# A change to a kernel

A Trainium2 kernel in raw Bass. Each change is traced through the code before it is run; then its result is given, and at the end why.

## The inputs

The reference program's inputs, by name, type and shape:

~~~text
x: float32 [4, 512, 512]
ctx_512: float32 [4, 1601, 128]
L0_attn_wq: float32 [512, 512]
L0_attn_wk: float32 [512, 256]
L0_attn_wv: float32 [512, 256]
L0_attn_wo: float32 [512, 512]
L0_xattn_Wq: float32 [512, 512]
L0_xattn_Wkv_expand: float32 [1024, 128]
L0_xattn_Wout: float32 [512, 512]
L0_ffn_weight1: bfloat16 [1408, 512]
L0_ffn_weight2: bfloat16 [1408, 512]
L0_ffn_weight3: bfloat16 [512, 1408]
~~~

## The kernel

This version passes the check below. Parts that the changes do not touch are left out, as marked.

~~~python
from contextlib import ExitStack
import concourse.bass as bass
from concourse import mybir
F32, F32R, BF16, I32 = mybir.dt.float32, mybir.dt.float32r, mybir.dt.bfloat16, mybir.dt.int32
ALU = mybir.AluOpType
ACT = mybir.ActivationFunctionType
AX = mybir.AxisListType
P = 128
B, S, D = 4, 512, 512
NH, HD = 16, 32
NP = NH // 2
KT = D // P
TT = S // P
L = 128
FF = 1408
FT = FF // P
SCALE = float(HD) ** -0.5
# ... lines 18 to 25 left out
class Chain:
    def __init__(self, eng, sem, base=0):
        self.eng, self.sem, self.base, self.n = eng, sem, base, 0
# ... lines 29 to 32 left out
    def need(self, n=None):
        self.eng.wait_ge(self.sem, self.base + (self.n if n is None else n))
def nf4_stage(nc, w_nat, wq_dram, w_self, xt_dram, wh, wl, xin, xh, xl):
    W, NB, E = 3, FF * D // 64, FF * D // P
# ... lines 37 to 40 left out
    GW = W * E // NG
    GB, GK = GW // 512, GW // 64
    NT = len(NF4_UPTO)
    RING = 5
    HT = GW // P // 2
    MAGIC = 12582912.0
    assert NT % RING == 0 and NG % 2 == 1 and W * E % NG == 0
    flat = nc.dram_tensor("nf4_scalers", (W, NB), BF16).ap()
    flatq = nc.dram_tensor("nf4_scalers_q", (W, NB), BF16).ap()
    ctx = ExitStack()
    with ctx:
        def sb(name, shape, dt):
            return ctx.enter_context(nc.sbuf_tensor(f"nf4_{name}", shape, dt))
        def sem(name):
            return ctx.enter_context(nc.semaphore(f"nf4_{name}"))
        nat = sb("nat", [P, W * E], BF16)
        scal = sb("scal", [P, W * C], BF16)
        rec = sb("rec", [P, W * C], F32)
        dqn = sb("dqn", [P, W * C], BF16)
        tot = sb("tot", [P, W], F32)
        onesq = sb("ones", [P, P], F32)
        ident = sb("ident", [P, P], BF16)
        mean = sb("mean", [P, W], BF16)
        meanf = sb("meanf", [P, W], F32)
        sc = sb("sc", [SB, W, SPB, 64], BF16)
        cen = sb("cen", [SB, W, SPB, 64], BF16)
        amax = sb("amax", [SB, W, SPB], BF16)
        ramax = sb("ramax", [SB, W, SPB], F32)
        qf = sb("qf", [SB, W, SPB], BF16)
        rqf = sb("rqf", [SB, W, SPB], F32)
        qs = sb("qs", [SB, W, SPB, 64], BF16)
        qr = sb("qr", [SB, W, SPB, 64], F32)
        dq = sb("dq", [SB, W, SPB, 64], BF16)
# ... lines 74 to 77 left out
        ws = sb("w_self", [P, KT, wh.shape[2]], F32)
        acc = ctx.enter_context(nc.psum_tensor("nf4_acc", [P, 2, GB * 512], F32))
        tp = ctx.enter_context(nc.psum_tensor("nf4_tp", [P, 2, 512], F32))
        nat_in = [sem(f"nat_in{w}") for w in range(W)]
# ... lines 82 to 85 left out
        ws_in, hi_ok, lo_ok = sem("w_self_in"), sem("w_hi_ok"), sem("w_lo_ok")
# ... lines 87 to 104 left out
        def blocks(t, g):
            at = g * GK
            v = t[:, at:at + GK] if isinstance(g, int) else t[:, bass.ds(at, GK)]
            return v[:, :, None].broadcast_to([P, GK, 64])
        @block.sync
        def _(sp):
            for w in range(W):
                sp.dma_start(nat[:, E * w:E * w + E], w_nat[w]).then_inc(nat_in[w], 16)
            for w in range(W):
                sp.wait_ge(scal_ok, w + 1)
                sp.dma_start(flat_rows(flat, w), by_row(scal, w)).then_inc(flat_out, 16)
            sp.wait_ge(flat_out, 16 * W)
# ... lines 117 to 119 left out
            sp.wait_ge(dq_ok, W)
            sp.dma_start(flatq.rearrange("w (p s k) -> p w s k", p=SB, s=SPB), dq[:, :, :, :]).then_inc(flatq_out, 16)
            sp.wait_ge(flatq_out, 16)
            for w in range(W):
# ... lines 124 to 126 left out
            def stage(g, parity, before):
                sp.wait_ge(tp_free, g * 2 + 4)
                at = g * GW
                sp.dma_start(wq_dram[:, at:at + GW] if isinstance(g, int) else wq_dram[:, bass.ds(at, GW)],
# ... lines 131 to 136 left out
        def _(pool):
# ... lines 138 to 143 left out
            def divide(g, parity):
                at = g * GW
                v = nat[:, at:at + GW] if isinstance(g, int) else nat[:, bass.ds(at, GW)]
# ... lines 147 to 151 left out
            for kt in range(KT):
                pool.wait_ge(hi_ok, kt + 1)
                pool.tensor_tensor(wl[:, kt, :], ws[:, kt, :], wh[:, kt, :].bitcast(F32), ALU.subtract).then_inc(lo_ok, 1)
            pool.wait_ge(lo_ok, KT)
# ... lines 156 to 166 left out
        def _(pe):
            pe.wait_ge(const_ok, 2)
            pe.wait_ge(tot_ok, 1)
            nc.tensor.matmul(tp[:, 0, 0:W], onesq[:, :], tot[:, :], start=True, stop=True).then_inc(sum_ok, 1)
            pe.sem_inc(step_used, RING)
            pe.sem_inc(tp_full, 4)
            def transposes(g, parity):
                pe.wait_ge(round_ok, g + 3)
                for h in range(2):
                    pe.wait_ge(tp_free, g * 2 + (h + 1))
                    for j in range(HT):
                        at = P * (HT * h + j)
                        last = nc.tensor.transpose(tp[:, h, :].bitcast(BF16)[:, P * j:P * j + P],
                                                   wr[:, parity, at:at + P], ident[:, :])
                    last.then_inc(tp_full, 1)
            def stage(g, parity, before, first=False):
                for k in range(NT):
# ... lines 184 to 186 left out
                    for b in range(GB):
                        at = slice(512 * b, 512 * b + 512)
                        last = nc.tensor.matmul(acc[:, parity, at], ident[:, :], steps[:, k % RING, at],
                                                start=k == 0, stop=k == NT - 1)
                    last.then_inc(step_used, 1)
# ... lines 192 to 197 left out
        def _(act):
# ... lines 199 to 206 left out
            for kt in range(KT):
# ... lines 208 to 213 left out
        def _(dve):
            V = nc.vector
            ch = Chain(dve, seq)
            for w in range(W):
                dve.wait_ge(nat_in[w], 16)
                V.tensor_reduce(scal[:, cols(w)], nat[:, E * w:E * w + E].rearrange("p (c k) -> p c k", k=64),
                                AX.X, ALU.max, apply_absolute_value=True).then_inc(scal_ok, 1)
            dve.wait_ge(scal_ok, W)
            V.reduce_sum(tot[:, :], scal[:, :].rearrange("p (w c) -> p w c", w=W), AX.X).then_inc(tot_ok, 1)
            V.reciprocal(rec[:, :], scal[:, :]).then_inc(rec_ok, 1)
            def round_trip(g, parity):
                dve.wait_ge(dqn_in, 16 * W)
# ... lines 226 to 241 left out
            ch.tick(V.tensor_scalar(mean[:, :], tp[:, 0, 0:W], 1.0 / NB, None, ALU.mult))
# ... lines 243 to 246 left out
            for w in range(W):
                ch.tick(V.tensor_scalar(cen[:, w], sc[:, w], meanf[0:SB, w:w + 1], None, ALU.subtract))
            ch.need()
            ch.tick(V.tensor_reduce(amax[:, :, :], cen[:, :, :, :], AX.X, ALU.max, apply_absolute_value=True))
# ... lines 251 to 256 left out
            for w in range(W):
# ... lines 258 to 263 left out
            for w in range(W):
                ch.tick(V.tensor_tensor(dq[:, w], qr[:, w], rqf[:, w, :, None].broadcast_to([SB, SPB, 64]), ALU.mult))
            ch.need()
            for w in range(W):
# ... lines 268 to 272 left out
def attention_stage(nc, tag, cross, weights, x_dram, xt_dram, ctx_dram, rope_dram, out_dram):
    NQ = KT
    NK = 4 if cross else 2
    DV = 512 if cross else 256
    WW = 1024 if cross else 1536
    NS = 5 if cross else 4
    LEAD = 2
    SLOTS = 4
    KS = 2 if cross else 1
    STK = 16 * (6 + 3 * KS)
    PW = 1536 if cross else 2048
    VU = DV * TT // 1024
# ... lines 285 to 289 left out
        wv_at, wo_at = (lambda kt: (kt, 768)), (lambda g: (g, 1024))
    KC = 1 if cross else KT
    NEXT = {2: ["x0", "x1"], 3: ["q0"], 4: ["k0"], 5: ["k1"], 6: ["q1"]} if cross else \
        {2: ["q0"], 3: ["k0"], 4: ["q1"]}
    RAW = [what for p in sorted(NEXT) for what in NEXT[p]]
    VALUES = [f"v{u}" for u in range(VU)]
# ... lines 296 to 308 stand in the diff
            return m * ST_PER + (ST_PRO + (ST_BATCH if more else ST_LAST).index(what) + 1)
# ... lines 310 to 323 stand in the diff
    with ctx:
        def sb(name, shape, dt):
            return ctx.enter_context(nc.sbuf_tensor(f"{tag}_{name}", shape, dt))
        def sem(name):
            return ctx.enter_context(nc.semaphore(f"{tag}_{name}"))
        if cross:
            wh = sb("w_hi", [P, NS, WW], F32R)
            wl = sb("w_lo", [P, NS, WW], F32R)
            xh = sb("x_hi", [P, KT, S], F32R)
            xl = sb("x_lo", [P, KT, S], F32R)
# ... lines 334 to 345 left out
            rtab = sb("rope_tab", [P, 2, S], F32)
        qh = sb("q_hi", [P, NQ, S], F32R)
        ql = sb("q_lo", [P, NQ, S], F32R)
        kh = sb("k_hi", [P, NK, S], F32R)
        kl = sb("k_lo", [P, NK, S], F32R)
        vv = sb("v", [P, TT, DV], F32)
# ... lines 352 to 358 stand in the diff
        pvr = sb("pv_raw", [P, 2, S], F32)
        sumT = sb("sum_T", [P, S], F32)
        rcp = sb("rcp", [P, 16], F32)
        rcpT = sb("rcp_T", [P, S], F32)
        oh = sb("o_hi", [P, NQ, S], F32R)
        ol = sb("o_lo", [P, NQ, S], F32R)
# ... lines 365 to 370 left out
        ones = sb("ones", [P, HD], F32)
        sco = ctx.enter_context(nc.psum_tensor(f"{tag}_scores", [P, 2, 512], F32))
        stt = ctx.enter_context(nc.psum_tensor(f"{tag}_scores_T", [P, 2, 1024], F32))
        pv = ctx.enter_context(nc.psum_tensor(f"{tag}_pv", [P, 2, 512], F32))
        w_in = [sem(f"w_in{s}") for s in range(KT + 2)] if cross else []
        w_hi_ok, w_lo_ok = sem("w_hi_ok"), sem("w_lo_ok")
# ... lines 377 to 379 left out
        c_in, c_split = sem("c_in"), sem("c_split")
        cut = sem("cut")
        swapped, turned, summed = sem("swapped"), sem("raw_cos"), sem("rope_sum")
        hi_ok, o_hi = sem("raw_hi_ok"), sem("o_hi_ok")
        stk = [sem(f"stack_in{s}") for s in range(SLOTS)]
        mro = [sem(f"mrow_in{s}") for s in range(SLOTS)]
# ... lines 386 to 392 stand in the diff
        CONSTS = 5 if cross else 3
        block = ctx.enter_context(nc.Block())
        def loop(eng, body):
            with eng.Fori(0, B - 1) as n:
                body(n, True)
            body(B - 1, False)
# ... lines 399 to 407 stand in the diff
            for i in range(PARTS):
                if i == PARTS - 1:
                    sp.wait_ge(w_in[i - 1], 16)
                sp.dma_start(part_buffer(i), weight_part(weights.rearrange("s p c -> p s c"), i)).then_inc(w_in[i], 16)
            if not cross:
                sp.dma_start(rtab[:, :, :], rope_dram).then_inc(tab_in, 16)
            def load_stacks(m, p, free=None):
                s = p % SLOTS
                tiles = ("q0" if p < 4 else "q1", "k1" if cross and p >= 4 else "k0")
                count = cut_count(m, max(tiles, key=RAW.index))
                if free is not None:
                    sp.wait_ge(st_full, free)
                    sp.sem_inc(slots_free, 1)
                for lo in range(2):
                    if lo:
                        sp.wait_ge(cut, count)
                    elif cross:
                        sp.wait_ge(st_free, st_count(m, max(tiles, key=RAW.index)))
                    else:
                        sp.wait_ge(hi_ok, count)
                    for r in range(2):
                        at = 64 * (p % 2) + HD * r
                        for row, src in ((64, ql),) if lo else ((0, qh), (32, qh)):
                            sp.dma_start(qst[row:row + HD, s, r, :].bitcast(F32),
                                         src[at:at + HD, p // 2, :].bitcast(F32)).then_inc(stk[s], 16)
                    for r in range(KS):
                        at, g = (64 * (p % 2) + HD * r, p // 2) if cross else (HD * (p % 4), p // 4)
                        for row, src in ((32, kl),) if lo else ((0, kh), (64, kh)):
                            sp.dma_start(kst[row:row + HD, s, r, :].bitcast(F32),
                                         src[at:at + HD, g, :].bitcast(F32)).then_inc(stk[s], 16)
            def step(m, p, more):
                if p + SLOTS < NP or more:
                    load_stacks(*((m, p + SLOTS) if p + SLOTS < NP else (m + 1, p + SLOTS - NP)),
                                st_count(m, ("exp", p, 1, 1), more))
# ... lines 442 to 446 left out
            for p in range(SLOTS):
                load_stacks(0, p)
            for p in EARLY:
                step(0, p, True)
            sp.sem_inc(y_out, 32)
            def body(n, more):
                for p in LATE:
                    step(n, p, more)
                if more:
                    for p in EARLY:
                        step(n + 1, p, True)
                store(n)
            loop(sp, body)
            sp.wait_ge(y_out, 32 * B + 32)
        @block.gpsimd
        def _(pool):
# ... lines 463 to 467 left out
            def load_context(m, free=None):
                if free is not None:
# ... lines 470 to 506 left out
            def rotate(m, what):
# ... lines 508 to 511 left out
                pool.wait_ge(st_free, st_count(m, what))
# ... lines 513 to 520 left out
            def lo_of_o(m, g):
                pool.wait_ge(o_hi, m * NQ + (g + 1))
# ... lines 523 to 532 left out
                pool.dma_start(y[:, :, :], x_dram[n].rearrange("(t p) d -> p t d", p=P)).then_inc(res_in, 16)
            def body(n, more):
                if more and cross:
                    load_x(n + 1)
                    load_context(n + 1, (c_split, n + 1))
                if more and not cross:
                    load_turned(n + 1)
# ... lines 540 to 545 stand in the diff
                        lo_of_o(n, p // 2 - 1)
                    if more and not cross:
                        for what in NEXT.get(p, []):
                            rotate(n + 1, what)
                lo_of_o(n, NQ - 1)
            loop(pool, body)
        @block.tensor
        def _(pe):
            T = nc.tensor
            def body(n, more, first=False):
                sc_base = 0 if first else SC_PRO
                st_base = 0 if first else ST_PRO
                nsc, nst = [0], [0]
                def sc_bank():
                    i = nsc[0]
                    nsc[0] += 1
                    if not first or i >= 2:
                        pe.wait_ge(sc_free, n * SC_PER + (sc_base + i - 1))
                    return sco[:, (sc_base + i) % 2, :]
                def st_bank():
                    i = nst[0]
                    nst[0] += 1
                    if not first or i >= 2:
                        pe.wait_ge(st_free, n * ST_PER + (st_base + i - 1))
                    return stt[:, (st_base + i) % 2, :]
                def products(out, a_hi, a_lo, b_hi, b_lo, start, stop):
                    T.matmul(out, a_hi, b_hi, start=start, stop=False)
                    T.matmul(out, a_hi, b_lo, start=False, stop=False)
                    return T.matmul(out, a_lo, b_hi, start=False, stop=stop)
                def maxima(m, p, units):
                    s = p % SLOTS
                    if 0 in units:
                        pe.wait_ge(stk[s], m * (2 * STK) + STK * (p // SLOTS + 1))
                    for u in units:
                        r, t = u // TT, u % TT
                        width = max(256, P * (t + 1)) if cross else S
                        bank = sc_bank()
                        last = T.matmul(bank[:, 0:width], qst[0:96, s, r, P * t:P * t + P],
                                        kst[0:96, s, r if cross else 0, 0:width], start=True, stop=not cross)
                        if cross:
                            last = T.matmul(bank[:, P * t:P * t + P], ident16[:, :], cmask[:, :], start=False, stop=True)
                        last.then_inc(sc_full, 1)
                def turn_maxima(m, p):
                    bank = sc_bank()
# ... lines 590 to 596 stand in the diff
                    for i in range(2):
                        t = 2 * h + i
                        q0, at = ((0, 0), (128, 512), (256, 0), (256, 256))[t] if cross else (0, 512 * i)
                        last = T.matmul(bank[:, at:at + S - q0], kst[0:98, s, r if cross else 0, P * t:P * t + P],
                                        qst[0:98, s, r, q0:S], start=True, stop=not cross)
                        if cross:
                            at += P if t == 3 else 0
                            last = T.matmul(bank[:, at:at + P], cmask[:, :], ident16[:, :], start=False, stop=True)
# ... lines 605 to 624 stand in the diff
                    for i in range(2):
                        for kt in range(KT):
                            c = 512 * i + P * kt
                            last = T.transpose(bank[:, c:c + P], xin[:, 2 * h + i, P * kt:P * kt + P], ident[:, :])
                    last.then_inc(st_full, 1)
                def project(m, what):
                    g0, of_context = 2 * int(what[1]), cross and what[0] == "k"
                    bank = st_bank()
                    if of_context:
                        pe.wait_ge(c_split, m + 1)
                    elif cross:
# ... lines 636 to 638 left out
                    kc = KC if what[0] == "k" else KT
                    for i in range(2):
                        for kt in range(kc):
                            s, c = (wk_at if what[0] == "k" else wq_at)(kt, g0 + i)
                            a_hi, a_lo = (chi[:, :], clo[:, :]) if of_context else (xh[:, kt, :], xl[:, kt, :])
                            last = products(bank[:, 512 * i:512 * i + 512], wh[:, s, c:c + P], wl[:, s, c:c + P],
                                            a_hi, a_lo, kt == 0, kt == kc - 1)
                    last.then_inc(st_full, 1)
                def project_values(m):
                    if cross:
                        pe.wait_ge(c_split, m + 1)
                    for u in range(VU):
                        bank = st_bank()
                        for i in range(TT // VU):
                            t = (TT // VU) * u + i
                            for kt in range(KC):
# ... lines 655 to 657 left out
                                last = products(bank[:, DV * i:DV * i + DV], a_hi, a_lo, wh[:, s, c:c + DV],
                                                wl[:, s, c:c + DV], kt == 0, kt == KC - 1)
                        last.then_inc(st_full, 1)
                def project_out(m):
                    for t0 in range(0, TT, 2):
                        banks = [sc_bank(), sc_bank()]
                        for gs in (range(NQ - 1), (NQ - 1,)):
                            pe.wait_ge(o_ok, m * NQ + gs[-1] + 1)
                            for i in range(2):
                                c = P * (t0 + i)
                                for g in gs:
                                    s, w0 = wo_at(g)
                                    last = products(banks[i], oh[:, g, c:c + P], ol[:, g, c:c + P], wh[:, s, w0:w0 + D],
                                                    wl[:, s, w0:w0 + D], g == 0, g == NQ - 1)
                                if gs[-1] == NQ - 1:
                                    last.then_inc(sc_full, 1)
                def make(m, what):
                    if what[0] == "x":
                        turn_x(m, int(what[1]))
                    else:
                        project(m, what)
                def step(m, p, ahead):
                    back = (m, p - 1) if p > 0 else None if first else (m - 1, NP - 1)
                    if first and p == 0:
# ... lines 682 to 701 stand in the diff
                if first:
                    pe.wait_ge(const_ok, 1)
                    for what in RAW:
                        if cross and what == "q0":
                            pe.wait_ge(w_hi_ok, PARTS - 1)
                            pe.wait_ge(w_lo_ok, PARTS - 1)
                        make(0, what)
                    pe.wait_ge(const_ok, CONSTS)
                    if cross:
                        pe.wait_ge(w_lo_ok, PARTS)
                    maxima(0, 0, range(8))
                    turn_maxima(0, 0)
                    maxima(0, 1, range(8))
                    for p in EARLY:
                        step(0, p, False if p + LEAD >= NP else True)
                    assert (nsc[0], nst[0]) == (SC_PRO, ST_PRO), (nsc, nst)
                    return
                for p in LATE:
                    step(n, p, more)
                if more:
                    for p in EARLY:
# ... lines 723 to 729 stand in the diff
            loop(pe, body)
        @block.scalar
        def _(act):
            def hi_of_weights(i):
                act.wait_ge(w_in[i], 16)
                nc.scalar.activation(weight_part(wh, i), part_buffer(i), ACT.Copy).then_inc(w_hi_ok, 1)
            for i in range(PARTS - 1):
                hi_of_weights(i)
            def body(n, more, first=False):
                nst = [0]
                def full():
                    i = nst[0]
                    nst[0] += 1
                    act.wait_ge(st_full, n * ST_PER + ((0 if first else ST_PRO) + i + 1))
                    return stt[:, ((0 if first else ST_PRO) + i) % 2, :]
                def evacuate(m, what):
                    bank = full()
                    if what[0] == "x":
                        for i in range(2):
                            t = 2 * int(what[1]) + i
                            nc.scalar.activation(xh[:, :, P * t:P * t + P],
                                                 bank[:, 512 * i:512 * i + 512].rearrange("p (k c) -> p k c", c=P), ACT.Copy)
                    if cross and what[0] != "x":
                        hi, g0 = qh if what[0] == "q" else kh, 2 * int(what[1])
                        if not first:
                            for s in range(SLOTS):
                                act.wait_ge(stk[s], (m - 1) * (2 * STK) + STK * (g0 // 2 + 1))
                        nc.scalar.activation(hi[:, g0:g0 + 2, :], bank.rearrange("p (a c) -> p a c", a=2), ACT.Copy)
# ... lines 758 to 763 left out
                    nc.scalar.activation(raw[:, :], bank, ACT.Copy).then_inc(st_free, 1)
                def values(m):
                    for u in range(VU):
                        bank = full()
                        if u == 0 and not first:
                            act.wait_ge(pv_done, m * NP)
                        k = TT // VU
# ... lines 771 to 808 stand in the diff
                            evacuate(m + 1, what)
                if first:
                    if not cross:
                        act.sem_inc(x_hi, 2)
                    for what in RAW:
                        evacuate(0, what)
                        if what == "x1":
                            hi_of_weights(PARTS - 1)
                    load_maxima(0, 0)
                    if cross:
                        act.wait_ge(w_lo_ok, PARTS)
                    nc.scalar.activation(pvr[:, 0, 0:HD], ones[:, :], ACT.Copy).then_inc(pv_free, 1)
                    for p in EARLY:
                        step(0, p, True)
                    return
                for p in LATE:
                    step(n, p, more)
                if more:
                    for p in EARLY:
                        step(n + 1, p, True)
                else:
                    copy_weighed(n, NQ - 1)
# ... lines 831 to 833 left out
        def _(dve):
            V = nc.vector
            def body(n, more, first=False, base=0):
                ch = Chain(dve, seq, base)
                nsc = [0]
                def full():
                    i = nsc[0]
                    nsc[0] += 1
                    dve.wait_ge(sc_full, n * SC_PER + ((0 if first else SC_PRO) + i + 1))
                    return sco[:, ((0 if first else SC_PRO) + i) % 2, :]
                def lo_of_weights(i):
                    dve.wait_ge(w_hi_ok, i + 1)
                    V.tensor_tensor(weight_part(wl, i), part_buffer(i), weight_part(wh, i).bitcast(F32),
                                    ALU.subtract).then_inc(w_lo_ok, 1)
# ... lines 848 to 852 left out
                def cut_raw(m, what):
                    dve.wait_ge(st_free, st_count(m, what))
# ... lines 855 to 865 left out
                def swap_waits(m, what):
                    dve.wait_ge(st_free, st_count(m, what))
# ... lines 868 to 872 left out
                def rotate_first(what):
# ... lines 874 to 877 left out
                    dve.wait_ge(st_free, st_count(0, what))
# ... lines 879 to 890 left out
                    V.tensor_copy(hi[:, 2 * int(what[1]):2 * int(what[1]) + 2, :], rsum[:, :, :]).then_inc(hi_ok, 1)
                def hi_of_raw(m, what):
                    g0 = 2 * int(what[1])
                    hi = qh if what[0] == "q" else kh
                    dve.wait_ge(summed, cut_count(m, what))
                    if not first:
# ... lines 897 to 908 stand in the diff
                    hi = mparts[:, p % 2, 0:8]
                    ch.tick(V.tensor_scalar(hi, mx[:, p % 2, :], -1.0, None, ALU.mult))
                    ch.need()
                    V.scalar_tensor_tensor(mparts[:, p % 2, 8:16], mx[:, p % 2, :], -1.0, hi.bitcast(F32),
                                           ALU.mult, ALU.subtract).then_inc(m_ok, 1)
                def rows(m, p):
                    bank = full()
                    if not (isinstance(m, int) and m == 0 and p < 2):
                        q = (p - 2) % NP
                        dve.wait_ge(mro[q % SLOTS], (m if p >= 2 else m - 1) * 64 + 32 * (q // SLOTS + 1))
                    V.tensor_copy(mrow[:, p % 2, :], bank[0:16, 0:P]).then_inc(sc_free, 1)
                def normalise(m, g):
                    dve.wait_ge(pv_free, m * NQ + (g + 2))
# ... lines 922 to 933 left out
                def add_residual(m):
                    dve.wait_ge(res_in, m * 16 + 16)
                    for t in range(TT):
                        bank = full()
                        V.tensor_tensor(y[:, t, :], bank, y[:, t, :], ALU.add).then_inc(sc_free, 1)
                        dve.wait_ge(sc_free, n * SC_PER + (SC_PRO + nsc[0]))
# ... lines 940 to 942 left out
                def layer_norm(ts):
# ... lines 944 to 946 left out
                    for t in ts:
                        last = V.tensor_scalar(y[:, t, :], y[:, t, :], mv[:, t, 0:1], nwt[:, 1, t:t + 1],
                                               ALU.subtract, ALU.mult)
                        if t < ts[-1]:
                            ch.tick(last)
                        else:
                            last.then_inc(ln_ok if t == TT - 1 else ln_half, 1)
                def step(m, p, ahead):
                    turn = (m, p + 1) if p + 1 < NP else (m + 1, 0) if ahead else None
# ... lines 956 to 961 stand in the diff
                        swap(m + 1, what)
# ... lines 963 to 970 stand in the diff
                        cut_raw(m + 1, "x0")
                    if p in (2, 4, 6):
                        normalise(m, p // 2 - 1)
                    if p == 0 and not first:
                        normalise(m - 1, NQ - 1)
                        add_residual(m - 1)
                    if p == 1 and not first:
                        layer_norm(range(TT // 2, TT))
                    if ahead:
                        if cross and p == 3:
                            split_context(m + 1)
                if first:
                    for i in range(PARTS - 1):
                        lo_of_weights(i)
                    if cross:
                        split_context(0)
                    for what in RAW:
                        if cross:
                            cut_raw(0, what)
                            if what == "x1":
# ... lines 991 to 999 stand in the diff
                for p in LATE:
                    step(n, p, more)
                if more:
                    for p in EARLY:
                        step(n + 1, p, True)
                else:
                    normalise(n, NQ - 1)
# ... lines 1007 to 1011 left out
            with dve.Fori(0, B - 1) as n:
                used = body(n, True, base=n * SEQ_PER + start)
                assert used == SEQ_PER, used
            body(B - 1, False, base=(B - 1) * SEQ_PER + start)
# ... lines 1016 to 1036 left out
def ffn_stage(nc, wq_dram, x_dram, out_dram):
    E = FF * KT
    TURN = 4
# ... lines 1040 to 1043 left out
    with ctx:
        def sb(name, shape, dt):
            return ctx.enter_context(nc.sbuf_tensor(f"ffn_{name}", shape, dt))
        def sem(name):
            return ctx.enter_context(nc.semaphore(f"ffn_{name}"))
# ... lines 1049 to 1051 left out
        w3 = sb("w3", [P, FT, KT, P], F32R)
        xin = sb("x_in", [P, TT, D], F32)
        xraw = sb("x_turned", [P, KT, S], F32)
        xh = sb("x_hi", [P, KT, S], F32R)
        xl = sb("x_lo", [P, KT, S], F32R)
# ... lines 1057 to 1068 left out
        py = ctx.enter_context(nc.psum_tensor("ffn_py", [P, TT, 512], F32))
# ... lines 1070 to 1080 left out
        def columns(w, part):
            cut_at = P * KT * FIRST
            return slice(E * w, E * w + cut_at) if part == 0 else slice(E * w + cut_at, E * w + E)
        A_PRO, B_PRO = len(A_TURNS), len(B_TURNS)
# ... lines 1085 to 1088 left out
        def loop(eng, body):
            with eng.Fori(0, B - 1) as n:
                body(n, True)
            body(B - 1, False)
        @block.sync
        def _(sp):
            sp.dma_start(xin[:, :, :], x_dram[0].rearrange("(t p) d -> p t d", p=P)).then_inc(x_in, 16)
            for part in range(2):
                if part == 1:
                    sp.wait_ge(x_in, 16)
                for w in range(2):
                    at = columns(w, part)
                    sp.dma_start(wb[:, at], wq_dram[:, at]).then_inc(w_in[2 * part + w], 16)
# ... lines 1102 to 1115 left out
            sp.wait_ge(y_out, 16 * B + 16)
# ... lines 1117 to 1123 left out
        def _(pe):
            T = nc.tensor
# ... lines 1126 to 1133 left out
            def turn(m, n, first):
                pe.wait_ge(x_in, m * 16 + 16)
                for kt in range(KT):
                    a = kt in A_TURNS
                    at = 0 if first else TURN + 1
                    bank = a_bank(n, at + kt, first) if a else b_bank(n, at + kt - A_PRO, first)
                    for t in range(TT):
                        last = T.transpose(bank[:, P * t:P * t + P], xin[:, t, P * kt:P * kt + P], ident[:, :])
                    last.then_inc(a_full if a else b_full, 1)
            def hidden(w, bank, f, full):
                i = 0
                for kt in range(KT):
                    for x in (xh, xl):
                        last = T.matmul(bank, w[:, P * (KT * f + kt):P * (KT * f + kt) + P], x[:, kt, :],
                                        start=i == 0, stop=i == 2 * KT - 1)
                        i += 1
                last.then_inc(full, 1)
            def contribute(n, f):
# ... lines 1152 to 1155 left out
                for t in range(TT):
                    for i, part in enumerate((hhi, hlo)):
                        last = T.matmul(py[:, t, :], part[:, f % 2, P * t:P * t + P], w3[:, f].rearrange("p t c -> p (t c)"),
                                        start=f == 0 and i == 0, stop=f == FT - 1 and i == 1)
                last.then_inc(y_done, 1)
            pe.wait_ge(const_ok, 1)
            turn(0, 0, True)
            pe.wait_ge(w_ok, 2)
            def body(n, more):
                pe.wait_ge(x_hi_ok, n + 1)
                pe.wait_ge(x_lo_ok, n + 1)
                for f in range(FT):
# ... lines 1168 to 1171 left out
                    if more and f == TURN:
                        turn(n + 1, n, False)
# ... lines 1174 to 1178 left out
        def _(act):
            A = nc.scalar
            def turned(n, at, first):
                for j, kt in enumerate(A_TURNS):
                    act.wait_ge(a_full, n * A_USES + ((0 if first else A_PRO) + at + j + 1))
                    A.activation(xraw[:, kt, :], pa[:, ((0 if first else A_PRO) + at + j) % 2, :],
# ... lines 1185 to 1193 left out
            A.activation(w3[:, :, :, :], wb[:, 2 * E:3 * E].rearrange("p (t f c) -> p f t c", t=KT, f=FT), ACT.Copy).then_inc(w_ok2, 1)
# ... lines 1195 to 1207 left out
        def _(dve):
            V = nc.vector
            def turned(n, at, first):
                dve.wait_ge(b_full, n * B_USES + ((0 if first else B_PRO) + at + 1))
                V.tensor_copy(xraw[:, 3, :], pb[:, ((0 if first else B_PRO) + at) % 2, :]).then_inc(b_free, 1)
# ... lines 1213 to 1217 left out
            for part in range(2):
                for w in range(2):
                    at, to = columns(w, part), columns(0, part)
                    dve.wait_ge(w_in[2 * part + w], 16)
                    V.tensor_copy(wd[w][:, to], wb[:, at]).then_inc(w_ok, 1)
# ... lines 1223 to 1234 left out
            def normalise(ch):
                reciprocal_sqrt(V, ch, mv[:, :, 1], nwt, nwi)
                for t in range(TT):
                    last = V.tensor_scalar(y[:, t, :], y[:, t, :], mv[:, t, 0:1], nwt[:, 1, t:t + 1],
                                           ALU.subtract, ALU.mult)
                    last.then_inc(ln_ok if t == TT - 1 else seq, 1)
# ... lines 1241 to 1273 left out
            with dve.Fori(0, B - 1) as n:
                used = body(n, True, n * SEQ_PER + start)
                assert used == SEQ_PER, used
            body(B - 1, False, (B - 1) * SEQ_PER + start)
def build(nc, x, xt, ctx_t, w_self, w_cross, rope, w_nat, out):
    x1 = nc.dram_tensor("x_after_self", (B, S, D), F32).ap()
    x2 = nc.dram_tensor("x_after_cross", (B, S, D), F32).ap()
    wq = nc.dram_tensor("w_nf4", (P, 3 * FF * KT), BF16).ap()
    with ExitStack() as ctx:
        made = [ctx.enter_context(nc.sbuf_tensor(name, [P, KT, width], dt)) for name, width, dt in (
# ... lines 1284 to 1289 left out
def _rope_tables():
    import numpy as np
    inv = (1.0 / 10000.0 ** (np.arange(0, HD, 2, dtype=np.float32) / np.float32(HD))).astype(np.float32)
    ang = np.arange(S, dtype=np.float32)[:, None] * inv[None, :]
    c, s = np.cos(ang).astype(np.float32).T, np.sin(ang).astype(np.float32).T
    cos, sin = np.repeat(c, 2, axis=0), np.repeat(s, 2, axis=0)
    sin[0::2] *= -1.0
    tab = np.stack([np.tile(cos, (P // HD, 1)), np.tile(sin, (P // HD, 1))], axis=1)
# ... lines 1298 to 1323 left out
        args.append(nc.dram_tensor(name, a.shape, mybir.dt.from_np(a.dtype), kind="ExternalInput").ap())
# ... lines 1325 to 1328 left out
~~~

## The check

Each version is built for the chip and then run in the instruction-level simulator with its race detector on. The run must end, and the outputs must be finite and agree with the reference within bounds. A version can fail by a data race, a semaphore race, a deadlock, NaN or inf, wrong values, a read of memory that it has not written, or a refusal by the build. The simulator fills memory that was never written with NaN and refuses most reads of bytes that still belong to an earlier tile.

## Change 1, to the kernel above

~~~diff
--- before.py
+++ after.py
@@ -296,13 +296,20 @@
     ROT = 2
     EARLY, LATE = range(ROT), range(ROT, NP)
     def exps(p):
-        return [("exp", p, r, h) for r in range(2) for h in range(2)]
+        return [("exp", p, h, r) for h in range(2) for r in range(2)]
     TAIL = exps(0) + VALUES + exps(1)
     ST_FIRST = RAW + TAIL
     ST_LAST = [u for p in LATE for u in exps(p)]
     ST_BATCH = [u for p in LATE for u in exps(p) + NEXT.get(p, [])] + TAIL
     ST_PRO, ST_PER = len(ST_FIRST), len(ST_BATCH)
-    SC_PRO, SC_PER = 9 * (LEAD + ROT) - 1, NP * 9 + TT
+    TURNED = [("max", 0), ("max", 1), ("rows",)] + [("max", u) for u in range(2, 8)]
+    def banks_of(p):
+        return [(what[0], (p + (1 if what[0] == "rows" else LEAD)) % NP) for what in TURNED]
+    SC_TAIL = banks_of(0) + [("out", t) for t in range(TT)] + banks_of(1)
+    SC_FIRST = [("max", 0)] * 8 + [("rows", 0)] + [("max", 1)] * 8 + banks_of(0) + banks_of(1)
+    SC_BATCH = [u for p in LATE for u in banks_of(p)] + SC_TAIL
+    SC_LAST = [u for p in LATE for u in banks_of(p) if p + (1 if u[0] == "rows" else LEAD) < NP]
+    SC_PRO, SC_PER = len(SC_FIRST), len(SC_BATCH)
     assert ST_PER % 2 == 0 and SC_PER % 2 == 0
     def st_count(m, what, more=True):
         if isinstance(what, tuple) and what[1] >= ROT:
@@ -310,14 +317,13 @@
         if isinstance(m, int) and m == 0:
             return ST_FIRST.index(what) + 1
         return m * ST_PER + (ST_PRO - ST_PER + ST_BATCH.index(what) + 1)
-    def rows_count(m, p):
-        step = p - 1
-        if step >= ROT:
-            return m * SC_PER + (SC_PRO + 9 * (step - ROT) + 1)
+    def rows_count(m, p, more):
+        at = (SC_BATCH if more else SC_LAST).index(("rows", p)) + 1
+        if p > ROT:
+            return m * SC_PER + (SC_PRO + at)
         if isinstance(m, int) and m == 0:
-            return 8 + 1 if p == 0 else 8 * LEAD + 2 + 9 * step
-        at = 9 * (NP - 1 - ROT) if p == 0 else 9 * (NP - ROT + step) + (TT if step > 0 else 0)
-        return m * SC_PER + (SC_PRO - SC_PER + at + 1)
+            return SC_FIRST.index(("rows", p)) + 1
+        return m * SC_PER + (SC_PRO - SC_PER + at)
     def cut_count(m, what):
         return m * len(RAW) + (RAW.index(what) + 1)
     ctx = ExitStack()
@@ -352,7 +358,7 @@
         raw = sb("raw", [P, 1024], F32)
         qst = sb("q_stack", [P, SLOTS, 2, S], F32R)
         kst = sb("k_stack", [P, SLOTS, KS, S], F32R)
-        pt = sb("probs", [P, 2, 2, PW], F32)
+        pt = sb("probs", [P, 2, PW], F32)
         mx = sb("mx", [P, 2, 8], F32)
         mparts = sb("m_parts", [P, 2, 16], F32R)
         mrow = sb("m_rows", [16, 2, P], F32R)
@@ -386,7 +392,7 @@
         sc_full, sc_free = sem("sc_full"), sem("sc_free")
         st_full, st_free = sem("st_full"), sem("st_free")
         m_ok = sem("m_ok")
-        pv_done, pv_free = sem("pv_done"), sem("pv_free")
+        pv_half, pv_done, pv_free = sem("pv_half"), sem("pv_done"), sem("pv_free")
         ln_half = sem("ln_half")
         o_ok, res_in, ln_ok, y_out = sem("o_ok"), sem("res_in"), sem("ln_ok"), sem("y_out")
         seq, pseq = sem("seq"), sem("pool_seq")
@@ -399,9 +405,10 @@
         def weight_part(t, i):
             return t[:, KT:KT + 1, :] if i == 0 else t[:, i - 1:i, 0:512] if i <= KT else t[:, 0:KT, 512:1024]
         def part_buffer(i):
-            at, slices, width = (0, 1, WW) if i == 0 else (WW + 512 * (i - 1), 1 if i <= KT else KT, 512)
-            v = pt[:, :, :, :].rearrange("p a b c -> p (a b c)")
-            return v[:, at:at + slices * width].rearrange("p (s c) -> p s c", s=slices)
+            if i > KT:
+                return y[:, :, :]
+            at, width = (0, WW) if i == 0 else (WW + 512 * (i - 1), 512)
+            return pt[:, :, :].rearrange("p a b -> p (a b)")[:, at:at + width].rearrange("p (s c) -> p s c", s=1)
         PARTS = KT + 2 if cross else 0
         @block.sync
         def _(sp):
@@ -540,6 +547,8 @@
                     lo_of_x(n + 1)
                 pool.wait_ge(const_ok, CONSTS)
                 pool.wait_ge(y_out, n * 32 + 32)
+                if cross:
+                    pool.wait_ge(w_lo_ok, PARTS)
                 load_residual(n)
                 for p in LATE:
                     if p % 2 == 0:
@@ -590,7 +599,7 @@
                     pe.wait_ge(m_ok, m * NP + (p + 1))
                     T.transpose(bank[0:16, 0:P], mparts[:, p % 2, :].bitcast(F32), ident[:, :]).then_inc(sc_full, 1)
                 def scores(m, p, u):
-                    s, r, h = p % SLOTS, u // 2, u % 2
+                    s, h, r = p % SLOTS, u // 2, u % 2
                     if u == 0:
                         pe.wait_ge(mro[s], m * 64 + 32 * (p // SLOTS + 1))
                     bank = st_bank()
@@ -605,20 +614,21 @@
                     last.then_inc(st_full, 1)
                 def weigh(m, p, t):
                     if t == 0:
-                        what = VALUES[-1] if p == 0 else ("exp", p, 1, 1)
-                        pe.wait_ge(st_free, st_count(m, what, more))
+                        pe.wait_ge(st_free, st_count(m, VALUES[-1] if p == 0 else ("exp", p, 0, 1), more))
                         if p % 2 == 0:
                             pe.wait_ge(pv_free, m * NQ + (p // 2 + 1))
+                    if t == 2:
+                        pe.wait_ge(st_free, st_count(m, ("exp", p, 1, 1), more))
                     q0, at = ((0, 0), (128, 512), (256, 1024), (384, 1408))[t] if cross else (0, 512 * t)
                     for sums in range(2):
                         for r in range(2):
                             c = HD * ((2 * p + r) if cross else p)
                             j = 2 * ((p + sums) % 2) + r
                             lhs = ones[:, :] if sums else vv[:, t, c:c + HD]
-                            last = T.matmul(pv[HD * j:HD * j + HD, sums, q0:S], lhs, pt[:, p % 2, r, at:at + S - q0],
+                            last = T.matmul(pv[HD * j:HD * j + HD, sums, q0:S], lhs, pt[:, r, at:at + S - q0],
                                             start=(t == 0), stop=(t == TT - 1))
-                    if t == TT - 1:
-                        last.then_inc(pv_done, 1)
+                    if t % 2:
+                        last.then_inc(pv_half if t == 1 else pv_done, 1)
                 def turn_x(m, h):
                     bank = st_bank()
                     pe.wait_ge(x_in, m * 16 + 16)
@@ -682,20 +692,28 @@
                         back = None
                     turn = (m, p + 1) if p + 1 < NP else (m + 1, 0) if ahead else None
                     fore = (m, p + LEAD) if p + LEAD < NP else (m + 1, p + LEAD - NP) if ahead else None
-                    for unit in "S0 W0 R0 S1 M0 W1 S2 M1 M2 W2 M3 S3 M4 M5 W3 M6 M7".split():
-                        kind, u = unit[0], int(unit[1])
-                        if kind == "S":
-                            scores(m, p, u)
-                        elif kind == "W" and back:
-                            weigh(*back, u)
-                        elif kind == "R" and turn:
-                            turn_maxima(*turn)
-                        elif kind == "M" and fore:
-                            maxima(*fore, (u,))
+                    def run(units):
+                        for unit in units.split():
+                            kind, u = unit[0], int(unit[1])
+                            if kind == "S":
+                                scores(m, p, u)
+                            elif kind == "B" and back:
+                                weigh(*back, u)
+                            elif kind == "W":
+                                weigh(m, p, u)
+                            elif kind == "R" and turn:
+                                turn_maxima(*turn)
+                            elif kind == "M" and fore:
+                                maxima(*fore, (u,))
+                    run("S0 M0 S1 M1 R0 B2 B3 M2 M3 S2 M4 S3 M5")
                     if p == 0:
+                        run("M6 M7")
                         project_values(m)
                         if not first:
                             project_out(m - 1)
+                        run("W0 W1")
+                    else:
+                        run("W0 W1 M6 M7")
                     if ahead:
                         for what in NEXT.get(p, []):
                             make(m + 1, what)
@@ -723,7 +741,7 @@
                         step(n + 1, p, True)
                     assert (nsc[0], nst[0]) == (SC_PER, ST_PER), (nsc, nst)
                 else:
-                    for t in range(TT):
+                    for t in range(2, TT):
                         weigh(n, NP - 1, t)
                     project_out(n)
             body(0, True, first=True)
@@ -771,38 +789,39 @@
                         nc.scalar.activation(vv[:, k * u:k * u + k, :].rearrange("p a c -> p (a c)"), bank,
                                              ACT.Copy).then_inc(st_free, 1)
                 def load_maxima(m, p):
-                    act.wait_ge(sc_free, rows_count(m, p))
+                    act.wait_ge(sc_free, rows_count(m, p, more))
                     for part in range(2):
                         act.dma_start(qst[96 + part:97 + part, p % SLOTS].rearrange("o r (t c) -> o (r t) c", c=P).bitcast(F32),
                                       mrow[8 * part:8 * part + 8, p % 2, :].bitcast(F32)).then_inc(mro[p % SLOTS], 16)
                 def hi_of_x(m, h):
                     act.wait_ge(x_in, m * 16)
                     nc.scalar.activation(xh[:, 2 * h:2 * h + 2, :], xin[:, 2 * h:2 * h + 2, :], ACT.Copy).then_inc(x_hi, 1)
-                def exponentials(m, p, ahead):
-                    for r in range(2):
-                        for h in range(2):
-                            bank = full()
-                            if r == 0 and h == 0 and not (first and p < 2):
-                                act.wait_ge(pv_done, m * NP + (p - 1))
-                            w = (896, 512)[h] if cross else 1024
-                            nc.scalar.activation(pt[:, p % 2, r, 1024 * h:1024 * h + w], bank[:, 0:w], ACT.Exp,
-                                                 scale=SCALE).then_inc(st_free, 1)
-                            if not cross and p == 2 and ahead and r == 0:
-                                hi_of_x(m + 1, h)
-                        if r == 0 and (p + 1 < NP or ahead):
-                            load_maxima(*((m, p + 1) if p + 1 < NP else (m + 1, 0)))
+                def exponential(m, p, h, r):
+                    bank = full()
+                    if r == 0 and not (first and p == 0):
+                        act.wait_ge(pv_done if h else pv_half, m * NP + p)
+                    w = (896, 512)[h] if cross else 1024
+                    nc.scalar.activation(pt[:, r, 1024 * h:1024 * h + w], bank[:, 0:w], ACT.Exp,
+                                         scale=SCALE).then_inc(st_free, 1)
                 def copy_weighed(m, g):
                     act.wait_ge(pv_done, m * NP + (2 * g + 2))
                     if not (isinstance(m, int) and m == 0 and g == 0):
                         act.wait_ge(o_ok, m * NQ + g)
                     nc.scalar.activation(pvr[:, :, :], pv[:, :, :], ACT.Copy).then_inc(pv_free, 1)
                 def step(m, p, ahead):
-                    exponentials(m, p, ahead)
+                    for r in range(2):
+                        exponential(m, p, 0, r)
                     if p in (2, 4, 6):
                         copy_weighed(m, p // 2 - 1)
+                    if p == 0 and not first:
+                        copy_weighed(m - 1, NQ - 1)
+                    if p + 1 < NP or ahead:
+                        load_maxima(*((m, p + 1) if p + 1 < NP else (m + 1, 0)))
+                    for r in range(2):
+                        exponential(m, p, 1, r)
+                        if not cross and p == 2 and ahead:
+                            hi_of_x(m + 1, r)
                     if p == 0:
-                        if not first:
-                            copy_weighed(m - 1, NQ - 1)
                         values(m)
                     if ahead:
                         for what in NEXT.get(p, []):
@@ -897,12 +916,11 @@
                         for s in range(SLOTS):
                             dve.wait_ge(stk[s], (m - 1) * (2 * STK) + STK * ((1 if what == "k0" else g0 // 2) + 1))
                     V.tensor_copy(hi[:, g0:g0 + 2, :], rsum[:, :, :]).then_inc(hi_ok, 1)
-                def maxima(p):
-                    for r in range(2):
-                        for t in range(TT):
-                            bank = full()
-                            out = mx[:, p % 2, 4 * r + t:4 * r + t + 1]
-                            V.reduce_max(out, bank[:, 0:P * (t + 1)] if cross else bank, AX.X).then_inc(sc_free, 1)
+                def maxima(p, units):
+                    for u in units:
+                        t = u % TT
+                        bank = full()
+                        V.reduce_max(mx[:, p % 2, u:u + 1], bank[:, 0:P * (t + 1)] if cross else bank, AX.X).then_inc(sc_free, 1)
                     return nsc[0]
                 def cut_maxima(p, uses):
                     dve.wait_ge(sc_free, n * SC_PER + ((0 if first else SC_PRO) + uses))
@@ -956,6 +974,9 @@
                     rotated = [] if cross or not ahead else NEXT.get(p - 1, [])
                     for what in rotated:
                         swap_waits(m + 1, what)
+                    fore = (p + LEAD) % NP if p + LEAD < NP or ahead else None
+                    if fore is not None:
+                        maxima(fore, range(2))
                     if turn:
                         rows(*turn)
                     for what in rotated:
@@ -963,8 +984,8 @@
                     for what in NEXT.get(p - 1, []) if cross and ahead else ():
                         if what != "x0":
                             cut_raw(m + 1, what)
-                    if p + LEAD < NP or ahead:
-                        cut_maxima((p + LEAD) % NP, maxima((p + LEAD) % NP))
+                    if fore is not None:
+                        cut_maxima(fore, maxima(fore, range(2, 8)))
                     for what in rotated:
                         hi_of_raw(m + 1, what)
                     if cross and p == 2 and ahead:
@@ -991,9 +1012,9 @@
                                 lo_of_weights(PARTS - 1)
                         else:
                             rotate_first(what)
-                    cut_maxima(0, maxima(0))
+                    cut_maxima(0, maxima(0, range(8)))
                     rows(0, 0)
-                    cut_maxima(1, maxima(1))
+                    cut_maxima(1, maxima(1, range(8)))
                     for p in EARLY:
                         step(0, p, True)
                     return ch.n
~~~

### Trace

1. The diff, in order.
- `exps` becomes h-major; `TURNED`, `banks_of`, `SC_TAIL`, `SC_FIRST`, `SC_BATCH` and `SC_LAST` describe the `sco` order; `rows_count` takes `more`.
- `pt` drops its parity dimension, to [P, 2, PW].
- Semaphore `pv_half` is added.
- `part_buffer` uses `pt` for i ≤ KT and `y` for the last part; the pool waits `w_lo_ok` before `load_residual`.
- `scores` and `weigh` are reindexed, with an extra wait at t == 2.
- The PE step is S0 M0 S1 M1 R0 B2 B3 M2 M3 S2 M4 S3 M5, then W0 W1 around M6 M7, with the projections between at p == 0. The tail weighs t = 2, 3.
- ScalarE splits `exponentials` and moves `copy_weighed`, `load_maxima` and `hi_of_x`.
- VectorE takes maxima 0 and 1 before `rows`, the rest after.

2. Bank constants. `SC_FIRST` = 8 + 1 + 8 + 9 + 9 = 35, against the old 9*4-1 = 35. `SC_BATCH` = 6*9 + 9 + 4 + 9 = 76, against 8*9+4 = 76. Both chains agree.

3. Do PE and VectorE use `sco` in one order? PE: M0 M1 R0 M2..M7, and at p = 0 then four outs. VectorE: `maxima(fore, range(2))`, `rows(*turn)`, `maxima(fore, range(2, 8))`, then `add_residual`. The last batch at p = 6 has turn (m,7) and no fore: PE issues only R0, VectorE only `rows`. At p = 7 neither issues. The orders match.

4. Does `rows_count` hit the right increment? (0,0): index 8, value 9. (0,1): 17 earlier units plus two maxima, value 20. (n,3): `SC_BATCH` index 2, so n*76+35+3. (n+1,0), in step 7: index 5*9+2 = 47, at = 48, value (n+1)*76+35-76+48 = n*76+83, the 48th use of body n. Rows 7 with `more` false: `SC_LAST` holds 36 units for p = 2..5, so at = 37, while `SC_BATCH` would give 39. `more` picks the right one. The first and last bodies never look up an absent row.

5. Does the h-major order agree everywhere? PE: `s, h, r = p % SLOTS, u // 2, u % 2`; ScalarE runs h = 0 with r = 0, 1, then h = 1. Both match `exps`. `("exp", p, 1, 1)` is still the last, so SP's stack release remains valid. `("exp", p, 0, 1)` `st_count` indexes the same lists, of which `ST_FIRST` and `ST_BATCH` share TAIL at their ends.

6. Can an exponential overwrite `pt` while PE reads it? `act.wait_ge(pv_done if h else pv_half, m * NP + p)`. `pv_half` rises once per pair at t = 1, so m*8+p means pair p-1 has read its first half; `pv_done` likewise for the second. Trips: (0,0) has no reader; (0,1) waits 1 and 1; (n,5) waits 8n+5; (n+1,0) waits 8n+8, met by weigh(n,7). Each wait at r == 0 also covers r = 1 on the same engine. In cross, h = 0 writes columns 0..895 and h = 1 writes 1024..1535. The reads are 0..511, 512..895, 1024..1279 and 1408..1535, all inside what was written in their half. Closed.

7. Does PE read before the write? t == 0 waits for `("exp", p, 0, 1)`, or the last values unit at p == 0; t == 2 waits for `("exp", p, 1, 1)`. Back for body n at p = 2 is (n,1): ST_PRO-ST_PER plus its TAIL index gives the same count as ST_FIRST for n = 0.

8. PSUM `pv`: `copy_weighed(m, p//2-1)` waits `pv_done` m*8+p, hence B3. The next even pair's W0 waits `pv_free` m*4+p/2+1, which that copy supplies. Groups stay sequential per quadrant: t 0, 1, later 2, 3, then the next pair. The Trainium skill's PSUM page says `first_mm` clears its bank × quadrant; no group is open there when W0 starts another.

9. Is there a cycle in a middle step? ScalarE at step 4: exp(4,0,*) needs `pv_half` 8m+4, from W1 in PE step 3. The copy needs B3 in PE step 4, which precedes S2 and needs only exp(3,1,1). `load_maxima` needs rows 5, whose R0 precedes B2. exp(4,1,*) needs B3 and S2, S3. W0 needs exp(4,0,1) and the copy, both available. PE's M4..M7 need only VectorE, whose rotation work depends on the previous step's projections and evacuations. No cycle.

10. Step 0 of batch m ≥ 1: PE runs B2 B3, all scores and M6 M7, then values and `project_out(m - 1)`. That needs `o_ok` for group 3: ScalarE's copy is now before exp h = 1 and needs B3 and `o_ok` for the groups before; VectorE's normalise follows `cut_maxima`, whose M7 PE issued before the projection. Pool's `lo_of_o` follows. `add_residual` gets its banks in order, then W0 W1. Had W0 preceded `project_values`, the wait for `VALUES[-1]` would never be met; here it comes after. Drained.

11. VectorE moved `mx` writes before `rows`. Does an earlier ordering disappear? Step p writes `mx` parity p+2, last read by the cut of pair p. `rows(p)`, one step earlier, waited for `turn_maxima(p)`, which waited `m_ok` for that cut. In the prologue `rows(0, 0)` does this before step 0. The same chain covers `mparts`. `cut_maxima` waits for the total `nsc[0]`, which includes `rows`, and `rows` also increments `sc_free`. Closed.

12. Weights in cross: `pt` holds 2*1536 = 3072 elements. Part 0 takes 0..1023, parts 1..4 reach 1024+4*512 = 3072, an exact fit. Part 5 is [P, 4, 512], the shape the residual DMA gives `y`. Its readers are ScalarE, then VectorE after `w_hi_ok`; the residual's DMA waits `w_lo_ok` 6. ScalarE waits the same count before its first exponential. The declaration of `y` and any aliasing are left out; the printed uses show no earlier user.

13. Stacks: M0 now precedes S1. For (m+1,0) in step 6 it needs k0, cut by VectorE in step 5 for cross and rotated in step 4 for self. Its slot is released by exp(4,1,1) reaching `st_full`. Both precede step 6. `hi_of_x` now follows h = 1 of step 2, yet PE first uses it for q0 after W1; values(m) was evacuated in step 0, so the old readers of `xh` are finished.

14. Space shrinks, and one semaphore per stage is added. No faults were found. The riskiest access is the single-buffered `pt` write under pair p-1's reads; the `pv_half`/`pv_done` wait at m*NP+p closes it. The forecast is a pass, with residual doubt in the undisplayed `y` lines.

Verdict before the run: it passes the check (chance of passing: 87 in 100).

### Result

The version passed the check. It also gave the right result on a Trainium2 chip.

## Why change 1 passed

A near version deadlocked:

~~~text
DeadlockException: Deadlock detected!
simulate(): machine quiescent with 12 timeline(s) still parked — deadlock:
  Core 0: ACT waits for DVE, DVE waits for ACT.
  The program has branches, so an instruction said to be still to come may never run.
  Core 0: ACT is stuck at I-3112 (DMACopy, kernel.py:793): self_sc_free (Sem155) is 300 and must be >= 302. DVE I-4037 (TensorTensor, kernel.py:955) would add 1, but comes 7 instructions after I-4025, where DVE is stuck; 3 more instructions would add to it.
[cut]
~~~

From that version to this one:

~~~diff
--- before.py
+++ after.py
@@ -309,4 +309,5 @@
     SC_FIRST = [("max", 0)] * 8 + [("rows", 0)] + [("max", 1)] * 8 + banks_of(0) + banks_of(1)
     SC_BATCH = [u for p in LATE for u in banks_of(p)] + SC_TAIL
+    SC_LAST = [u for p in LATE for u in banks_of(p) if p + (1 if u[0] == "rows" else LEAD) < NP]
     SC_PRO, SC_PER = len(SC_FIRST), len(SC_BATCH)
     assert ST_PER % 2 == 0 and SC_PER % 2 == 0
@@ -317,6 +318,6 @@
             return ST_FIRST.index(what) + 1
         return m * ST_PER + (ST_PRO - ST_PER + ST_BATCH.index(what) + 1)
-    def rows_count(m, p):
-        at = SC_BATCH.index(("rows", p)) + 1
+    def rows_count(m, p, more):
+        at = (SC_BATCH if more else SC_LAST).index(("rows", p)) + 1
         if p > ROT:
             return m * SC_PER + (SC_PRO + at)
@@ -789,5 +790,5 @@
                                              ACT.Copy).then_inc(st_free, 1)
                 def load_maxima(m, p):
-                    act.wait_ge(sc_free, rows_count(m, p))
+                    act.wait_ge(sc_free, rows_count(m, p, more))
                     for part in range(2):
                         act.dma_start(qst[96 + part:97 + part, p % SLOTS].rearrange("o r (t c) -> o (r t) c", c=P).bitcast(F32),
~~~

The easiest place to break was the count that `load_maxima` waits for in the last batch. `SC_BATCH` lists maxima 0 and 1 before `("rows", 7)` at p = 6. With `more` false there is no pair 8, so PE and VectorE use only the row bank there. `SC_LAST` drops those two units through `p + (1 if u[0] == "rows" else LEAD) < NP`, and `(SC_BATCH if more else SC_LAST)` selects it.

For m = 3, `SC_LAST` gives 3*76 + 35 + 37 = 300. The near version used `SC_BATCH` and got 3*76 + 35 + 39 = 302. Its message shows exactly that: `self_sc_free` is 300 and must be at least 302, at ACT's DMACopy I-3112.

The next increments are the four residual adds, I-4037 and three more. They come after I-4025, where DVE is stuck; this is likely the `pv_free` wait of `normalise(n, NQ - 1)`. That wait needs ACT's final `copy_weighed`, which ACT issues after `load_maxima`. The rule comes from the code and the message: a waited count must be reachable from increments that do not depend on what the waiter issues after the wait.

The shared `pt` is held by `pv_done if h else pv_half` at `m * NP + p`.

The trace in hindsight. The forecast was right. Step 4 decided it: it found 37 against 39 for row 7 and that `more` picks the reachable value, which the near version's 300 against 302 confirms. Step 6 closed the single-buffered `pt`, step 10 the place of W0 after the value projection. Step 12 rested on the left-out declaration of `y`; the pass shows no fault from it in the simulator, and the chip run gave the right result.

To carry over. When a change reorders units inside a loop whose last trip omits some of them, recount each semaphore target for that last trip from the units really issued, and check that the increments it needs do not come after the waiter.
